# A change to a kernel

A Trainium2 kernel in Tile for eight cores. Each change is traced through the code before it is run; then its result is given, and at the end why.

## The inputs

From the reference program:

~~~python
kernel_name = 'mk_seq_preln_d1_jaxref_r8_046dd5'
~~~

The reference program's inputs, by name, type and shape, before any split over the cores:

~~~text
L0_attn_hidden_states: bfloat16 [8, 512, 256]
L0_attn_q_w: bfloat16 [2048, 256]
L0_attn_q_b: bfloat16 [2048]
L0_attn_k_w: bfloat16 [2048, 256]
L0_attn_k_b: bfloat16 [2048]
L0_attn_v_w: bfloat16 [2048, 256]
L0_attn_v_b: bfloat16 [2048]
L0_attn_a_w: bfloat16 [16, 256]
L0_attn_a_b: bfloat16 [16]
L0_attn_b_w: bfloat16 [16, 256]
L0_attn_b_b: bfloat16 [16]
L0_attn_og_w: bfloat16 [2048, 256]
L0_attn_o_w: bfloat16 [256, 2048]
L0_attn_o_b: bfloat16 [256]
L0_ffn_w_fc: bfloat16 [640, 256]
L0_ffn_w_proj: bfloat16 [256, 640]
~~~

## The kernel

This version passes the check below.

~~~python
import concourse.bass as bass
import concourse.tile as tile
from concourse import mybir
from concourse.masks import make_identity
F32 = mybir.dt.float32
BF16 = mybir.dt.bfloat16
AF = mybir.ActivationFunctionType
ALU = mybir.AluOpType
NH, D, H, L = 16, 128, 256, 512
NT = L // 128
HF = 640
NF = HF // 128
BLOCKS = [(0, 2), (2, 1), (3, 1)]
NB = len(BLOCKS)
LN_EPS = 1e-5
NORM_EPS2 = float(D) * 1e-24
def input_shard_spec():
    return {"L0_attn_hidden_states": (("core_a", "core_b", "hbm"), None, None)}
def kernel(tc, ins, outs):
    nc = tc.nc
    x_d = ins["L0_attn_hidden_states"][0]
    out_d = outs[0]
    import contextlib
    with contextlib.ExitStack() as es:
        cst = es.enter_context(tc.sbuf_pool(name="cst", bufs=1))
        wk = es.enter_context(tc.sbuf_pool(name="wk", bufs=4))
        ps = es.enter_context(tc.psum_pool(name="ps", bufs=6))
        psy = es.enter_context(tc.psum_pool(name="psy", bufs=2))
        dr = es.enter_context(tc.tile_pool(name="dr", bufs=1, space=bass.MemoryType.DRAM))
        def mm(shape, dtype=F32, name="mm"):
            return ps.tile(shape, dtype, tag="mm", name=name)
        ET = mybir.EngineType
        es.enter_context(tc.manual_schedule(engines={ET.PE, ET.Activation, ET.DVE, ET.Pool}))
        xt = cst.tile([128, NT, H], BF16, name="xt")
        xv = x_d.rearrange("(t p) f -> p t f", p=128)
        nc.sync.dma_start(out=xt[:, 0:2, :], in_=xv[:, 0:2, :])
        nc.scalar.dma_start(out=xt[:, 2:4, :], in_=xv[:, 2:4, :])
        qkb_row = cst.tile([32, D], BF16, name="qkb_row")
        nc.scalar.dma_start(out=qkb_row[0:16, :], in_=ins["L0_attn_q_b"][:].rearrange("(h d) -> h d", d=D))
        nc.scalar.dma_start(out=qkb_row[16:32, :], in_=ins["L0_attn_k_b"][:].rearrange("(h d) -> h d", d=D))
        wT = {}
        for nm in ("q", "k", "v", "og"):
            wT[nm] = cst.tile([128, 2, NH * D], BF16, name=f"w{nm}T")
        bwT = cst.tile([128, 2, NH], BF16, name="bwT")
        owT = cst.tile([128, NH, H], BF16, name="owT")
        fcT = cst.tile([128, 2, HF], BF16, name="fcT")
        pjT = cst.tile([128, NF, H], BF16, name="pjT")
        vb = cst.tile([128, NH * D], BF16, name="vb")
        ob = cst.tile([128, H], BF16, name="ob")
        bb = cst.tile([128, NH], BF16, name="bb")
        def wload(nm, g):
            sl = slice(g * 512, (g + 1) * 512)
            nc.sync.dma_start_transpose(out=wT[nm][:, :, sl], in_=ins[f"L0_attn_{nm}_w"][sl, :])
        wload("q", 0)
        wload("k", 0)
        nc.sync.dma_start_transpose(out=bwT[:], in_=ins["L0_attn_b_w"][:, :])
        nc.sync.dma_start(out=bb[:], in_=ins["L0_attn_b_b"][:].partition_broadcast(128))
        for g in range(1, 4):
            wload("q", g)
            wload("k", g)
        wload("v", 0)
        wload("og", 0)
        nc.sync.dma_start(out=vb[:], in_=ins["L0_attn_v_b"][:].partition_broadcast(128))
        nc.sync.dma_start_transpose(out=owT[:], in_=ins["L0_attn_o_w"][:, :])
        nc.sync.dma_start_transpose(out=fcT[:], in_=ins["L0_ffn_w_fc"][:, :])
        nc.sync.dma_start_transpose(out=pjT[:], in_=ins["L0_ffn_w_proj"][:, :])
        for g in range(1, 4):
            wload("og", g)
            wload("v", g)
        nc.sync.dma_start(out=ob[:], in_=ins["L0_attn_o_b"][:].partition_broadcast(128))
        wz = cst.tile([128, 512], BF16, name="wz")
        nc.vector.memset(wz[:], 0.0)
        eps_t = cst.tile([128, 1], F32, name="eps_t")
        nc.vector.memset(eps_t[:], LN_EPS)
        ones_c = cst.tile([128, 1], BF16, name="ones_c")
        nc.vector.memset(ones_c[:], 1.0)
        ones_f = cst.tile([128, 128], F32, name="ones_f")
        nc.vector.memset(ones_f[:], 1.0)
        dummy = cst.tile([128, 1], F32, name="dummy")
        nc.scalar.activation(dummy[:], eps_t[:], AF.Sqrt)
        ident = cst.tile([128, 128], BF16, name="ident")
        make_identity(nc, ident[:])
        mask = cst.tile([128, 128], BF16, name="mask")
        nc.gpsimd.memset(mask[:], 1.0)
        nc.gpsimd.affine_select(out=mask[:], in_=mask[:], compare_op=ALU.is_ge, fill=0.0, base=0,
                                pattern=[[1, 128]], channel_multiplier=-1)
        nc.gpsimd.memset(mask[0:64, 64:128], 0.0)
        wps = mm([128, 512], name="warm")
        def warm(n, cols=512):
            for _ in range(n):
                nc.tensor.matmul(wps[:, 0:cols], lhsT=wz[:, 0:128], rhs=wz[:, 0:cols], start=True, stop=True)
        warm(10)
        I32 = mybir.dt.int32
        def rsqrt_steps(eng, w, y, n, nm):
            ti = wk.tile([128, n], I32, name=f"nt{nm}", bufs=2)
            a = wk.tile([128, n], F32, name=f"na{nm}", bufs=2)
            eng.tensor_scalar(ti[:], w.bitcast(I32), 1, None, ALU.arith_shift_right)
            yield
            eng.tensor_scalar(y.bitcast(I32), ti[:], -1.0, 1597463007.0, ALU.mult, ALU.add)
            yield
            for _ in range(3):
                eng.tensor_tensor(a[:], y, y, ALU.mult)
                yield
                eng.scalar_tensor_tensor(a[:], a[:], -0.5, w, ALU.mult, ALU.mult)
                yield
                eng.scalar_tensor_tensor(y, a[:], 1.5, y, ALU.add, ALU.mult)
                yield
        def normalize(eng, dst, src, mean, rs):
            if eng == "act":
                nb = wk.tile([128, 1], F32, name="nb")
                nc.vector.scalar_tensor_tensor(nb[:], mean, -1.0, rs, ALU.mult, ALU.mult)
                nc.scalar.activation(dst, src, AF.Identity, scale=rs, bias=nb[:])
            else:
                eng.tensor_scalar(dst, src, mean, rs, ALU.subtract, ALU.mult)
        hsT = cst.tile([128, 2, L], BF16, name="hsT")
        mv1 = cst.tile([128, NT, 2], F32, name="mv1")
        rs1 = cst.tile([128, NT], F32, name="rs1")
        for half in range(2):
            for t in (2 * half, 2 * half + 1):
                st = wk.tile([128, 6], F32, name="st1")
                nc.vector.bn_stats(out=st[:], in_=xt[:, t, :])
                nc.vector.bn_aggr(out=mv1[:, t, :], in_=st[:])
            hl = slice(2 * half, 2 * half + 2)
            nc.scalar.activation(rs1[:, hl], mv1[:, hl, 1], AF.Sqrt, bias=eps_t[:])
        tps = []
        for half in range(2):
            hl = slice(2 * half, 2 * half + 2)
            nc.vector.reciprocal(rs1[:, hl], rs1[:, hl])
            for t in (2 * half, 2 * half + 1):
                hs = wk.tile([128, H], BF16, name="hs1")
                normalize("act" if t == 3 else nc.vector, hs[:], xt[:, t, :], mv1[:, t, 0:1], rs1[:, t:t + 1])
                tp = mm([128, 2, 128], BF16, name="tp1")
                for kb in range(2):
                    nc.tensor.transpose(tp[:, kb, :], hs[:, kb * 128:(kb + 1) * 128], ident[:])
                warm(1, 256)
                tps.append(tp)
        for t in (0, 1, 2, 3):
            dst = hsT[:, :, t * 128:(t + 1) * 128]
            if t == 3:
                nc.vector.tensor_copy(dst, tps[t][:])
            else:
                nc.scalar.copy(dst, tps[t][:])
        bps = mm([128, 32], BF16, name="bps")
        nc.tensor.transpose(bps[:], qkb_row[:], ident[0:32, 0:32])
        qkb = cst.tile([128, 32], F32, name="qkb")
        nc.vector.tensor_copy(qkb[:], bps[:])
        qT = cst.tile([128, NH, L], BF16, name="qT")
        kT = cst.tile([128, NH, L], BF16, name="kT")
        ssq = psy.tile([128, 2, 2, 8, NT], F32, name="ssq", tag="y")
        rn = cst.tile([128, 2, 2, 8, NT], F32, name="rn")
        rqd = dr.tile([64, 128], BF16, name="rqd")
        rqbc = cst.tile([128, NH * L], BF16, name="rqbc")
        sqs = {}
        K_ON_ACT = (4, 6, 7, 9, 11, 13, 15)
        Q_SQ_DVE = (3, 8, 13)
        def qk_proj(h):
            for j, (nm, dst) in enumerate((("q", qT), ("k", kT))):
                p = mm([128, L], name="qk")
                for kb in range(2):
                    nc.tensor.matmul(p[:], lhsT=wT[nm][:, kb, h * D:(h + 1) * D], rhs=hsT[:, kb, :],
                                     start=kb == 0, stop=kb == 1)
                bias = qkb[:, j * 16 + h:j * 16 + h + 1]
                if j == 1 and h not in K_ON_ACT:
                    nc.vector.tensor_scalar(dst[:, h, :], p[:], bias, None, ALU.add)
                else:
                    nc.scalar.activation(dst[:, h, :], p[:], AF.Identity, bias=bias)
                sq = wk.tile([128, L], BF16, name=f"sq{j}")
                eng = nc.gpsimd if j == 0 and h not in Q_SQ_DVE else nc.vector
                eng.tensor_tensor(sq[:], dst[:, h, :], dst[:, h, :], ALU.mult)
                sqs[h, j] = sq
        def qk_sums(h):
            for j in range(2):
                sq = sqs.pop((h, j))
                for t in range(NT):
                    nc.tensor.matmul(ssq[:, h // 8, j, h % 8, t:t + 1], lhsT=sq[:, t * 128:(t + 1) * 128],
                                     rhs=ones_c[:], start=True, stop=True)
        bz = cst.tile([128, NT, NH], F32, name="bz")
        beta = cst.tile([128, NH, NT], F32, name="beta")
        rkb = cst.tile([128, NH, NT], F32, name="rkb")
        def norm_steps(g):
            w = wk.tile([128, 64], F32, name="nw", bufs=2)
            nc.vector.tensor_scalar(w[:], ssq[:, g, :, :, :].rearrange("p a h t -> p (a h t)"), NORM_EPS2, None,
                                    ALU.max)
            yield
            y = rn[:, g, :, :, :].rearrange("p a h t -> p (a h t)")
            yield from rsqrt_steps(nc.vector, w[:], y, 64, "n")
            rqb = wk.tile([128, 32], BF16, name="rqb", bufs=2)
            nc.vector.tensor_copy(rqb[:], rn[:, g, 0, :, :].rearrange("p h t -> p (h t)"))
            yield
            rqp = mm([32, 128], BF16, name="rqp")
            nc.tensor.transpose(rqp[:], rqb[:], ident[:])
            nc.vector.tensor_tensor(rkb[:, g * 8:(g + 1) * 8, :], rn[:, g, 1, :, :],
                                    beta[:, g * 8:(g + 1) * 8, :], ALU.mult)
            yield
            rqs = wk.tile([32, 128], BF16, name="rqs", bufs=2)
            nc.vector.tensor_copy(rqs[:], rqp[:])
            nc.sync.dma_start(out=rqd[g * 32:(g + 1) * 32, :], in_=rqs[:])
            sl = slice(g * 8 * L, (g + 1) * 8 * L)
            src = rqd[g * 32:(g + 1) * 32, :].rearrange("a b -> (a b)")
            nc.sync.dma_start(out=rqbc[:, sl], in_=src.partition_broadcast(128))
            yield
        def beta_logits():
            bp = mm([128, NT, NH], name="bp")
            for t in range(NT):
                for kb in range(2):
                    nc.tensor.matmul(bp[:, t, :], lhsT=hsT[:, kb, t * 128:(t + 1) * 128], rhs=bwT[:, kb, :],
                                     start=kb == 0, stop=kb == 1)
            nc.vector.tensor_tensor(bz[:], bp[:], bb[:].unsqueeze(1).to_broadcast([128, NT, NH]), ALU.add)
        def betas():
            nc.scalar.activation(beta[:].rearrange("p h t -> p t h"), bz[:], AF.Softplus)
            nc.scalar.activation(dummy[:], eps_t[:], AF.Silu)
        tern = {}
        fsc = cst.tile([128, 1], F32, name="fsc")
        def tern_steps(w, nm):
            wf = w[:].rearrange("p a b -> p (a b)")
            n = wf.shape[1]
            C = n // 5
            ab = cst.tile([128, 5], F32, name=f"ab{nm}")
            for c in range(5):
                nc.vector.tensor_reduce(ab[:, c:c + 1], wf[:, c * C:(c + 1) * C], mybir.AxisListType.X, ALU.add,
                                        apply_absolute_value=True)
                yield
            p = mm([128, 5], name=f"abp{nm}")
            nc.tensor.matmul(p[:], lhsT=ones_f[:], rhs=ab[:], start=True, stop=True)
            s = cst.tile([128, 1], F32, name=f"abs{nm}")
            nc.vector.tensor_reduce(s[:], p[:], mybir.AxisListType.X, ALU.add)
            m = cst.tile([128, 1], F32, name=f"mean{nm}")
            nc.vector.tensor_scalar(m[:], s[:], 1.0 / (n * 128), 1e-5, ALU.mult, ALU.max)
            yield
            th = cst.tile([128, 2], F32, name=f"th{nm}")
            nc.vector.tensor_scalar(th[:, 0:1], m[:], 0.7, None, ALU.mult)
            nc.vector.tensor_scalar(th[:, 1:2], m[:], -0.7, None, ALU.mult)
            yield
            lo = cst.tile([128, n], BF16, name=f"lo{nm}")
            nc.vector.tensor_scalar(lo[:], wf, th[:, 1:2], None, ALU.is_lt)
            yield
            nc.vector.tensor_scalar(wf, wf, th[:, 0:1], None, ALU.is_gt)
            yield
            for c in range(5):
                cs = slice(c * C, (c + 1) * C)
                nc.gpsimd.tensor_tensor(wf[:, cs], wf[:, cs], lo[:, cs], ALU.subtract)
                yield
            tern[nm] = m
        def tern_all():
            yield from tern_steps(fcT, "fc")
            yield from tern_steps(pjT, "pj")
            nc.vector.tensor_tensor(fsc[:], tern["fc"][:], tern["fc"][:], ALU.mult)
            nc.vector.tensor_tensor(fsc[:], fsc[:], tern["pj"][:], ALU.mult)
            yield
        def pull(gens, n):
            while n and gens:
                try:
                    next(gens[0])
                    n -= 1
                except StopIteration:
                    gens.pop(0)
        side = []
        for h in range(NH + 2):
            if h < NH:
                qk_proj(h)
            if h >= 2:
                qk_sums(h - 2)
            if h == 1:
                beta_logits()
                betas()
            pull(side, 2)
            if h == 9:
                side.append(norm_steps(0))
        xo = cst.tile([128, NT, H], F32, name="xo")
        fin = cst.tile([128, NT, H], BF16, name="fin")
        hs2T = cst.tile([128, 2, L], BF16, name="hs2T")
        x1 = cst.tile([128, NT, H], F32, name="x1")
        items = [(b, h) for b in range(NB) for h in range(NH)]
        nk = len(items)
        vs, st2, ys = {}, {}, {}
        def v_piece(b, g, t):
            p = mm([128, 512], name="v")
            for kb in range(2):
                nc.tensor.matmul(p[:], lhsT=hsT[:, kb, t * 128:(t + 1) * 128],
                                 rhs=wT["v"][:, kb, g * 512:(g + 1) * 512], start=kb == 0, stop=kb == 1)
            v = wk.tile([128, 512], BF16, name="v_sb", bufs=8)
            nc.vector.tensor_tensor(v[:], p[:], vb[:, g * 512:(g + 1) * 512], ALU.add)
            vs[g, t] = v
        def stage_gs(k):
            b, h = items[k]
            t0, nt = BLOCKS[b]
            N = nt * 128
            gsp = mm([128, 2, N], name="gs")
            for kb in range(2):
                nc.tensor.matmul(gsp[:, 0, :], lhsT=wT["og"][:, kb, h * D:(h + 1) * D],
                                 rhs=hsT[:, kb, t0 * 128:t0 * 128 + N], start=kb == 0, stop=kb == 1)
            for i in range(nt):
                tsl = slice((t0 + i) * 128, (t0 + i + 1) * 128)
                nc.tensor.matmul(gsp[:, 1, i * 128:(i + 1) * 128], lhsT=kT[:, h, tsl], rhs=qT[:, h, tsl],
                                 start=True, stop=True)
            gs = wk.tile([128, N], BF16, name=f"gsb{nt}", bufs=6)
            nc.scalar.activation(gs[:], gsp[:, 0, :], AF.Silu)
            sc = wk.tile([128, nt, 128], BF16, name=f"sc{nt}", bufs=6)
            for i in range(nt):
                nc.scalar.activation(sc[:, i, :], gsp[:, 1, i * 128:(i + 1) * 128], AF.Copy,
                                     scale=rkb[:, h, t0 + i:t0 + i + 1])
            gr = wk.tile([128, N], BF16, name=f"gr{nt}", bufs=6)
            nc.gpsimd.tensor_tensor(gr[:], gs[:], rqbc[:, h * L + t0 * 128:h * L + t0 * 128 + N], ALU.mult)
            st2[k] = (sc, gr)
        def stage_pt(k):
            b, h = items[k]
            t0, nt = BLOCKS[b]
            sc, gr = st2[k]
            pt = wk.tile([128, nt, 128], BF16, name=f"pt{nt}", bufs=6)
            nc.vector.tensor_tensor(pt[:], sc[:], mask[:].unsqueeze(1).to_broadcast([128, nt, 128]), ALU.mult)
            st2[k] = (pt, gr)
        def stage_pv(k):
            b, h = items[k]
            t0, nt = BLOCKS[b]
            N = nt * 128
            pt, gr = st2[k]
            op = mm([128, N], name="o")
            for i in range(nt):
                nc.tensor.matmul(op[:, i * 128:(i + 1) * 128],
                                 lhsT=vs[h // 4, t0 + i][:, (h % 4) * D:(h % 4 + 1) * D],
                                 rhs=pt[:, i, :], start=True, stop=True)
            go = wk.tile([128, N], BF16, name=f"go{nt}", bufs=6)
            st2[k] = (op, gr, go)
        def stage_go(k):
            op, gr, go = st2[k]
            nc.vector.tensor_tensor(go[:], op[:], gr[:], ALU.mult)
        def stage_y(k):
            b, h = items[k]
            t0, nt = BLOCKS[b]
            go = st2.pop(k)[2]
            if h == 0:
                ys[b] = psy.tile([128, nt, H], F32, name="y", tag="y")
            for i in range(nt):
                nc.tensor.matmul(ys[b][:, i, :], lhsT=go[:, i * 128:(i + 1) * 128], rhs=owT[:, h, :],
                                 start=h == 0 and i == 0, stop=h == NH - 1, skip_group_check=True)
        every = [cst.tile([128, nt, 8, H], BF16, name=f"every{b}") for b, (t0, nt) in enumerate(BLOCKS)]
        def ffn_steps(b, last):
            t0, nt = BLOCKS[b]
            N = nt * 128
            for i in range(nt):
                nc.vector.tensor_tensor(x1[:, t0 + i, :], ys[b][:, i, :], xo[:, t0 + i, :], ALU.add)
                yield
            mv = wk.tile([128, nt, 2], F32, name="mv2", bufs=2)
            rs = wk.tile([128, nt], F32, name="rs2", bufs=2)
            for i in range(nt):
                st = wk.tile([128, 6], F32, name="st2", bufs=2)
                nc.vector.bn_stats(out=st[:], in_=x1[:, t0 + i, :])
                yield
                nc.vector.bn_aggr(out=mv[:, i, :], in_=st[:])
                yield
            if last:
                nc.scalar.activation(rs[:], mv[:, :, 1], AF.Sqrt, bias=eps_t[:])
                nc.vector.reciprocal(rs[:], rs[:])
            else:
                w = wk.tile([128, nt], F32, name="lw", bufs=2)
                nc.vector.tensor_scalar(w[:], mv[:, :, 1], LN_EPS, None, ALU.add)
                yield
                yield from rsqrt_steps(nc.vector, w[:], rs[:], nt, "l")
            for i in range(nt):
                t = t0 + i
                hs = wk.tile([128, H], BF16, name="hs2")
                normalize(nc.vector, hs[:], x1[:, t, :], mv[:, i, 0:1], rs[:, i:i + 1])
                yield
                tp = mm([128, 2, 128], BF16, name="tp2")
                for kb in range(2):
                    nc.tensor.transpose(tp[:, kb, :], hs[:, kb * 128:(kb + 1) * 128], ident[:])
                nc.vector.tensor_copy(hs2T[:, :, t * 128:(t + 1) * 128], tp[:])
                yield
            f = wk.tile([128, NF, N], BF16, name="f", bufs=2)
            for c in range(NF):
                fp = mm([128, N], name="fc")
                for kb in range(2):
                    nc.tensor.matmul(fp[:], lhsT=fcT[:, kb, c * 128:(c + 1) * 128],
                                     rhs=hs2T[:, kb, t0 * 128:t0 * 128 + N], start=kb == 0, stop=kb == 1)
                r = wk.tile([128, N], BF16, name="r")
                nc.scalar.activation(r[:], fp[:], AF.Relu)
                yield
                nc.vector.tensor_tensor(f[:, c, :], r[:], r[:], ALU.mult)
                yield
            for i in range(nt):
                t = t0 + i
                pp = mm([128, H], name="pj")
                for c in range(NF):
                    nc.tensor.matmul(pp[:], lhsT=f[:, c, i * 128:(i + 1) * 128], rhs=pjT[:, c, :],
                                     start=c == 0, stop=c == NF - 1)
                yield
                nc.vector.scalar_tensor_tensor(fin[:, t, :], pp[:], fsc[:], x1[:, t, :], ALU.mult, ALU.add)
                yield
            for i in range(nt):
                cc.remote_dma_broadcast_einops(every[b][:, i, :, :], fin[:, t0 + i, :], remote_sem=cc.sems[b],
                                               repeat="R p f -> S p R f")
            cc.wait_inc(cc.sems[b], 16 * nt, acquire=[every[b][:]])
            for i in range(nt):
                t = t0 + i
                nc.sync.dma_start(out=out_d[:, t * 128:(t + 1) * 128, :].rearrange("r p f -> p r f"),
                                  in_=every[b][:, i, :, :])
            yield
        vat = {}
        for b, (t0, nt) in enumerate(BLOCKS):
            for g in range(4):
                for i in range(nt):
                    vat.setdefault(b * NH + 4 * g - 4 + 2 * i, []).append((b, g, t0 + i))
        for k in sorted(k for k in vat if k < 0):
            for piece in vat[k]:
                v_piece(*piece)
            pull(side, 2)
        for k in range(3):
            stage_gs(k)
            pull(side, 3)
            if k >= 1:
                stage_pt(k - 1)
        side.append(norm_steps(1))
        side.append(tern_all())
        nc.gpsimd.tensor_tensor(xo[:], xt[:], ob[:].unsqueeze(1).to_broadcast([128, NT, H]), ALU.add)
        with tc.collective(replica_groups=[list(range(8))], shared_outs=[e[:] for e in every], sems=NB) as cc:
            YL = 1
            for k in range(nk + YL):
                if k < nk:
                    stage_pv(k)
                if k + 3 < nk:
                    stage_gs(k + 3)
                if k >= YL:
                    stage_y(k - YL)
                    b, h = items[k - YL]
                    if h == NH - 1 and b < NB - 1:
                        side.append(ffn_steps(b, False))
                if k + 2 < nk:
                    stage_pt(k + 2)
                pull(side, 1)
                if k < nk:
                    stage_go(k)
                for piece in vat.get(k, ()):
                    v_piece(*piece)
                pull(side, 2)
                if k == nk - 2:
                    nc.scalar.activation(dummy[:], eps_t[:], AF.Sqrt)
            pull(side, 10000)
            side.append(ffn_steps(NB - 1, True))
            pull(side, 10000)
~~~

## The check

Each version is built for the chip and then run in the instruction-level simulator with its race detector on. The run must end, and the outputs must be finite and agree with the reference within bounds. A version can fail by a data race, a semaphore race, a deadlock, NaN or inf, wrong values, a read of memory that it has not written, or a refusal by the build. The simulator fills memory that was never written with NaN and refuses most reads of bytes that still belong to an earlier tile. Tile gives a tile its slot at its first write; tiles of one tag take their slots in the order in which the code first writes them, while other ready work may be reordered; a deadlock over slots is found when the kernel is built.

## Change 1, to the kernel above

~~~diff
--- before.py
+++ after.py
@@ -10,7 +10,7 @@
 NT = L // 128
 HF = 640
 NF = HF // 128
-BLOCKS = [(0, 2), (2, 1), (3, 1)]
+BLOCKS = [(0, 2), (2, 2)]
 NB = len(BLOCKS)
 LN_EPS = 1e-5
 NORM_EPS2 = float(D) * 1e-24
@@ -24,13 +24,13 @@
     with contextlib.ExitStack() as es:
         cst = es.enter_context(tc.sbuf_pool(name="cst", bufs=1))
         wk = es.enter_context(tc.sbuf_pool(name="wk", bufs=4))
-        ps = es.enter_context(tc.psum_pool(name="ps", bufs=6))
+        ps = es.enter_context(tc.psum_pool(name="ps", bufs=3))
         psy = es.enter_context(tc.psum_pool(name="psy", bufs=2))
         dr = es.enter_context(tc.tile_pool(name="dr", bufs=1, space=bass.MemoryType.DRAM))
         def mm(shape, dtype=F32, name="mm"):
             return ps.tile(shape, dtype, tag="mm", name=name)
         ET = mybir.EngineType
-        es.enter_context(tc.manual_schedule(engines={ET.PE, ET.Activation, ET.DVE, ET.Pool}))
+        es.enter_context(tc.manual_schedule(engines={ET.PE, ET.Activation, ET.DVE, ET.Pool, ET.SP}))
         xt = cst.tile([128, NT, H], BF16, name="xt")
         xv = x_d.rearrange("(t p) f -> p t f", p=128)
         nc.sync.dma_start(out=xt[:, 0:2, :], in_=xv[:, 0:2, :])
@@ -51,9 +51,13 @@
         def wload(nm, g):
             sl = slice(g * 512, (g + 1) * 512)
             nc.sync.dma_start_transpose(out=wT[nm][:, :, sl], in_=ins[f"L0_attn_{nm}_w"][sl, :])
+        def wrest(nm):
+            dst, src = {"ow": (owT, "L0_attn_o_w"), "fc": (fcT, "L0_ffn_w_fc"), "pj": (pjT, "L0_ffn_w_proj"),
+                        "bw": (bwT, "L0_attn_b_w")}[nm]
+            nc.sync.dma_start_transpose(out=dst[:], in_=ins[src][:, :])
         wload("q", 0)
         wload("k", 0)
-        nc.sync.dma_start_transpose(out=bwT[:], in_=ins["L0_attn_b_w"][:, :])
+        wrest("bw")
         nc.sync.dma_start(out=bb[:], in_=ins["L0_attn_b_b"][:].partition_broadcast(128))
         for g in range(1, 4):
             wload("q", g)
@@ -61,13 +65,10 @@
         wload("v", 0)
         wload("og", 0)
         nc.sync.dma_start(out=vb[:], in_=ins["L0_attn_v_b"][:].partition_broadcast(128))
-        nc.sync.dma_start_transpose(out=owT[:], in_=ins["L0_attn_o_w"][:, :])
-        nc.sync.dma_start_transpose(out=fcT[:], in_=ins["L0_ffn_w_fc"][:, :])
-        nc.sync.dma_start_transpose(out=pjT[:], in_=ins["L0_ffn_w_proj"][:, :])
-        for g in range(1, 4):
-            wload("og", g)
-            wload("v", g)
-        nc.sync.dma_start(out=ob[:], in_=ins["L0_attn_o_b"][:].partition_broadcast(128))
+        late = [lambda: wrest("ow"), lambda: (wload("og", 1), wload("v", 1), wrest("fc")),
+                lambda: (wrest("pj"), wload("og", 2), wload("v", 2)),
+                lambda: (wload("og", 3), wload("v", 3),
+                         nc.sync.dma_start(out=ob[:], in_=ins["L0_attn_o_b"][:].partition_broadcast(128)))]
         wz = cst.tile([128, 512], BF16, name="wz")
         nc.vector.memset(wz[:], 0.0)
         eps_t = cst.tile([128, 1], F32, name="eps_t")
@@ -80,11 +81,12 @@
         nc.scalar.activation(dummy[:], eps_t[:], AF.Sqrt)
         ident = cst.tile([128, 128], BF16, name="ident")
         make_identity(nc, ident[:])
-        mask = cst.tile([128, 128], BF16, name="mask")
+        mask = cst.tile([128, 64], BF16, name="mask")
         nc.gpsimd.memset(mask[:], 1.0)
-        nc.gpsimd.affine_select(out=mask[:], in_=mask[:], compare_op=ALU.is_ge, fill=0.0, base=0,
-                                pattern=[[1, 128]], channel_multiplier=-1)
-        nc.gpsimd.memset(mask[0:64, 64:128], 0.0)
+        for c in range(2):
+            half = mask[c * 64:(c + 1) * 64, :]
+            nc.gpsimd.affine_select(out=half, in_=half, compare_op=ALU.is_ge, fill=0.0, base=0,
+                                    pattern=[[1, 64]], channel_multiplier=-1)
         wps = mm([128, 512], name="warm")
         def warm(n, cols=512):
             for _ in range(n):
@@ -146,58 +148,67 @@
         nc.vector.tensor_copy(qkb[:], bps[:])
         qT = cst.tile([128, NH, L], BF16, name="qT")
         kT = cst.tile([128, NH, L], BF16, name="kT")
-        ssq = psy.tile([128, 2, 2, 8, NT], F32, name="ssq", tag="y")
-        rn = cst.tile([128, 2, 2, 8, NT], F32, name="rn")
+        ssq = psy.tile([128, 4, 2, 4, NT], F32, name="ssq", tag="y")
+        rn = cst.tile([128, 4, 2, 4, NT], F32, name="rn")
         rqd = dr.tile([64, 128], BF16, name="rqd")
-        rqbc = cst.tile([128, NH * L], BF16, name="rqbc")
+        rqbc = cst.tile([128, NH, L], BF16, name="rqbc")
         sqs = {}
-        K_ON_ACT = (4, 6, 7, 9, 11, 13, 15)
-        Q_SQ_DVE = (3, 8, 13)
+        K_ON_DVE = (0, 1, 2, 3, 5, 8, 11, 14)
+        Q_SQ_DVE = (4, 7, 9, 12, 15)
+        def qk_banks(h):
+            if h % 3 == 0:
+                t = ps.tile([128, 2, 512], F32, tag="op", name="qk2", bufs=1)
+                return t[:, 0, :], t[:, 1, :]
+            if h % 3 == 1:
+                return mm([128, L], name="qk")[:], mm([128, L], name="qk")[:]
+            return mm([128, L], name="qk")[:], ps.tile([128, L], F32, tag="S", name="qks", bufs=1)[:]
         def qk_proj(h):
-            for j, (nm, dst) in enumerate((("q", qT), ("k", kT))):
-                p = mm([128, L], name="qk")
+            for j, (nm, dst, p) in enumerate(zip("qk", (qT, kT), qk_banks(h))):
                 for kb in range(2):
-                    nc.tensor.matmul(p[:], lhsT=wT[nm][:, kb, h * D:(h + 1) * D], rhs=hsT[:, kb, :],
+                    nc.tensor.matmul(p, lhsT=wT[nm][:, kb, h * D:(h + 1) * D], rhs=hsT[:, kb, :],
                                      start=kb == 0, stop=kb == 1)
                 bias = qkb[:, j * 16 + h:j * 16 + h + 1]
-                if j == 1 and h not in K_ON_ACT:
-                    nc.vector.tensor_scalar(dst[:, h, :], p[:], bias, None, ALU.add)
+                if j == 1 and h in K_ON_DVE:
+                    nc.vector.tensor_scalar(dst[:, h, :], p, bias, None, ALU.add)
                 else:
-                    nc.scalar.activation(dst[:, h, :], p[:], AF.Identity, bias=bias)
+                    nc.scalar.activation(dst[:, h, :], p, AF.Identity, bias=bias)
+            for j in range(2):
+                dst = (qT, kT)[j]
                 sq = wk.tile([128, L], BF16, name=f"sq{j}")
                 eng = nc.gpsimd if j == 0 and h not in Q_SQ_DVE else nc.vector
                 eng.tensor_tensor(sq[:], dst[:, h, :], dst[:, h, :], ALU.mult)
                 sqs[h, j] = sq
         def qk_sums(h):
-            for j in range(2):
+            for j in (1, 0):
                 sq = sqs.pop((h, j))
                 for t in range(NT):
-                    nc.tensor.matmul(ssq[:, h // 8, j, h % 8, t:t + 1], lhsT=sq[:, t * 128:(t + 1) * 128],
+                    nc.tensor.matmul(ssq[:, h // 4, j, h % 4, t:t + 1], lhsT=sq[:, t * 128:(t + 1) * 128],
                                      rhs=ones_c[:], start=True, stop=True)
         bz = cst.tile([128, NT, NH], F32, name="bz")
         beta = cst.tile([128, NH, NT], F32, name="beta")
         rkb = cst.tile([128, NH, NT], F32, name="rkb")
         def norm_steps(g):
-            w = wk.tile([128, 64], F32, name="nw", bufs=2)
+            w = wk.tile([128, 32], F32, name="nw", bufs=2)
             nc.vector.tensor_scalar(w[:], ssq[:, g, :, :, :].rearrange("p a h t -> p (a h t)"), NORM_EPS2, None,
                                     ALU.max)
             yield
             y = rn[:, g, :, :, :].rearrange("p a h t -> p (a h t)")
-            yield from rsqrt_steps(nc.vector, w[:], y, 64, "n")
-            rqb = wk.tile([128, 32], BF16, name="rqb", bufs=2)
+            yield from rsqrt_steps(nc.vector, w[:], y, 32, "n")
+            rqb = wk.tile([128, 16], BF16, name="rqb", bufs=2)
             nc.vector.tensor_copy(rqb[:], rn[:, g, 0, :, :].rearrange("p h t -> p (h t)"))
-            yield
-            rqp = mm([32, 128], BF16, name="rqp")
+            nc.vector.tensor_tensor(rkb[:, g * 4:(g + 1) * 4, :], rn[:, g, 1, :, :],
+                                    beta[:, g * 4:(g + 1) * 4, :], ALU.mult)
+            yield 2
+            rqp = mm([16, 128], BF16, name="rqp")
             nc.tensor.transpose(rqp[:], rqb[:], ident[:])
-            nc.vector.tensor_tensor(rkb[:, g * 8:(g + 1) * 8, :], rn[:, g, 1, :, :],
-                                    beta[:, g * 8:(g + 1) * 8, :], ALU.mult)
-            yield
-            rqs = wk.tile([32, 128], BF16, name="rqs", bufs=2)
+            yield 2
+            rqs = wk.tile([16, 128], BF16, name="rqs", bufs=2)
             nc.vector.tensor_copy(rqs[:], rqp[:])
-            nc.sync.dma_start(out=rqd[g * 32:(g + 1) * 32, :], in_=rqs[:])
-            sl = slice(g * 8 * L, (g + 1) * 8 * L)
-            src = rqd[g * 32:(g + 1) * 32, :].rearrange("a b -> (a b)")
-            nc.sync.dma_start(out=rqbc[:, sl], in_=src.partition_broadcast(128))
+            nc.sync.dma_start(out=rqd[g * 16:(g + 1) * 16, :], in_=rqs[:])
+            src = rqd[g * 16:(g + 1) * 16, :].rearrange("a b -> (a b)")
+            nc.sync.dma_start(out=rqbc[:, g * 4:(g + 1) * 4, :].rearrange("p h l -> p (h l)"),
+                              in_=src.partition_broadcast(128))
+            late.pop(0)()
             yield
         def beta_logits():
             bp = mm([128, NT, NH], name="bp")
@@ -215,15 +226,19 @@
             wf = w[:].rearrange("p a b -> p (a b)")
             n = wf.shape[1]
             C = n // 5
-            ab = cst.tile([128, 5], F32, name=f"ab{nm}")
-            for c in range(5):
-                nc.vector.tensor_reduce(ab[:, c:c + 1], wf[:, c * C:(c + 1) * C], mybir.AxisListType.X, ALU.add,
-                                        apply_absolute_value=True)
-                yield
-            p = mm([128, 5], name=f"abp{nm}")
+            lo = cst.tile([128, n], BF16, name=f"lo{nm}")
+            ab = cst.tile([128, 4], F32, name=f"ab{nm}")
+            for c in range(4):
+                cs = slice(c * n // 4, (c + 1) * n // 4)
+                nc.scalar.activation(lo[:, cs], wf[:, cs], AF.Abs, accum_out=ab[:, c:c + 1])
+                yield
+            yield 2
+            p = mm([128, 4], name=f"abp{nm}")
             nc.tensor.matmul(p[:], lhsT=ones_f[:], rhs=ab[:], start=True, stop=True)
+            yield 2
             s = cst.tile([128, 1], F32, name=f"abs{nm}")
             nc.vector.tensor_reduce(s[:], p[:], mybir.AxisListType.X, ALU.add)
+            yield
             m = cst.tile([128, 1], F32, name=f"mean{nm}")
             nc.vector.tensor_scalar(m[:], s[:], 1.0 / (n * 128), 1e-5, ALU.mult, ALU.max)
             yield
@@ -231,7 +246,6 @@
             nc.vector.tensor_scalar(th[:, 0:1], m[:], 0.7, None, ALU.mult)
             nc.vector.tensor_scalar(th[:, 1:2], m[:], -0.7, None, ALU.mult)
             yield
-            lo = cst.tile([128, n], BF16, name=f"lo{nm}")
             nc.vector.tensor_scalar(lo[:], wf, th[:, 1:2], None, ALU.is_lt)
             yield
             nc.vector.tensor_scalar(wf, wf, th[:, 0:1], None, ALU.is_gt)
@@ -247,193 +261,243 @@
             nc.vector.tensor_tensor(fsc[:], tern["fc"][:], tern["fc"][:], ALU.mult)
             nc.vector.tensor_tensor(fsc[:], fsc[:], tern["pj"][:], ALU.mult)
             yield
-        def pull(gens, n):
-            while n and gens:
-                try:
-                    next(gens[0])
-                    n -= 1
-                except StopIteration:
-                    gens.pop(0)
         side = []
-        for h in range(NH + 2):
-            if h < NH:
-                qk_proj(h)
-            if h >= 2:
-                qk_sums(h - 2)
-            if h == 1:
-                beta_logits()
-                betas()
-            pull(side, 2)
-            if h == 9:
-                side.append(norm_steps(0))
+        def pull(n):
+            for _ in range(n):
+                for one in list(side):
+                    if one[1]:
+                        one[1] -= 1
+                        continue
+                    try:
+                        one[1] = next(one[0]) or 0
+                        break
+                    except StopIteration:
+                        side.remove(one)
+        def add(gen):
+            side.append([gen, 0])
         xo = cst.tile([128, NT, H], F32, name="xo")
         fin = cst.tile([128, NT, H], BF16, name="fin")
         hs2T = cst.tile([128, 2, L], BF16, name="hs2T")
         x1 = cst.tile([128, NT, H], F32, name="x1")
-        items = [(b, h) for b in range(NB) for h in range(NH)]
-        nk = len(items)
-        vs, st2, ys = {}, {}, {}
-        def v_piece(b, g, t):
+        items = [(b, g) for b in range(NB) for g in range(4)]
+        nj = len(items)
+        vs, mrs, scs, pts, gss, ops, gos, ys = {}, {}, {}, {}, {}, {}, {}, {}
+        def v_piece(J, i):
+            b, g = items[J]
+            t = BLOCKS[b][0] + i
             p = mm([128, 512], name="v")
             for kb in range(2):
                 nc.tensor.matmul(p[:], lhsT=hsT[:, kb, t * 128:(t + 1) * 128],
                                  rhs=wT["v"][:, kb, g * 512:(g + 1) * 512], start=kb == 0, stop=kb == 1)
-            v = wk.tile([128, 512], BF16, name="v_sb", bufs=8)
+            v = wk.tile([128, 512], BF16, name="v_sb", bufs=4)
             nc.vector.tensor_tensor(v[:], p[:], vb[:, g * 512:(g + 1) * 512], ALU.add)
-            vs[g, t] = v
-        def stage_gs(k):
-            b, h = items[k]
-            t0, nt = BLOCKS[b]
+            vs[J, i] = v
+        def mr(J):
+            b, g = items[J]
+            t0 = BLOCKS[b][0]
+            m = wk.tile([128, 4, 2, 64], BF16, name="mr", bufs=3)
+            for t in range(2):
+                nc.gpsimd.tensor_tensor(
+                    m[:, :, t, :], mask[:].unsqueeze(1).to_broadcast([128, 4, 64]),
+                    rkb[:, g * 4:g * 4 + 4, t0 + t].unsqueeze(2).to_broadcast([128, 4, 64]), ALU.mult)
+            mrs[J] = m
+        def stage_s(J):
+            b, g = items[J]
+            t0 = BLOCKS[b][0]
+            sp = ps.tile([128, 4, 2, 64], F32, tag="S", name="S", bufs=1)
+            for hh in range(4):
+                for t in range(2):
+                    for c in range(2):
+                        tk = slice((t0 + t) * 128 + c * 64, (t0 + t) * 128 + c * 64 + 64)
+                        nc.tensor.matmul(sp[c * 64:(c + 1) * 64, hh, t, :], lhsT=kT[:, g * 4 + hh, tk],
+                                         rhs=qT[:, g * 4 + hh, tk], start=True, stop=True, skip_group_check=True)
+            sc = wk.tile([128, 512], BF16, name="sc", bufs=2)
+            nc.scalar.copy(sc[:], sp[:].rearrange("p h t i -> p (h t i)"))
+            scs[J] = sc
+        def stage_pt(J):
+            pt = wk.tile([128, 4, 2, 64], BF16, name="pt", bufs=2)
+            nc.vector.tensor_tensor(pt[:].rearrange("p h t i -> p (h t i)"), scs.pop(J)[:],
+                                    mrs.pop(J)[:].rearrange("p h t i -> p (h t i)"), ALU.mult)
+            pts[J] = pt
+        def stage_pv(J):
+            pt = pts.pop(J)
+            op = ps.tile([128, 2, 4, 2, 64], F32, tag="op", name="op", bufs=1)
+            for hh in range(4):
+                for t in range(2):
+                    for c in range(2):
+                        nc.tensor.matmul(op[:, c, hh, t, :],
+                                         lhsT=vs[J, t][c * 64:(c + 1) * 64, hh * D:(hh + 1) * D],
+                                         rhs=pt[c * 64:(c + 1) * 64, hh, t, :], start=True, stop=True,
+                                         skip_group_check=True)
+            ops[J] = op
+        def stage_og(J, pr, eng):
+            b, g = items[J]
+            t0 = BLOCKS[b][0]
+            p = mm([128, 2, 256], name="og")
+            h0 = g * 4 + pr * 2
+            for hh in range(2):
+                for kb in range(2):
+                    nc.tensor.matmul(p[:, hh, :], lhsT=wT["og"][:, kb, (h0 + hh) * D:(h0 + hh + 1) * D],
+                                     rhs=hsT[:, kb, t0 * 128:t0 * 128 + 256], start=kb == 0, stop=kb == 1)
+            gs = wk.tile([128, 2, 256], BF16, name="gs", bufs=2)
+            nc.scalar.activation(gs[:], p[:], AF.Silu)
+            gss[J, pr] = gs
+        def stage_gr(J, pr, eng):
+            b, g = items[J]
+            t0 = BLOCKS[b][0]
+            h0 = g * 4 + pr * 2
+            gr = wk.tile([128, 2, 256], BF16, name="gr", bufs=4)
+            eng.tensor_tensor(gr[:], gss[J, pr][:], rqbc[:, h0:h0 + 2, t0 * 128:t0 * 128 + 256], ALU.mult)
+            gss[J, pr] = gr
+        def stage_go(J, pr):
+            go = wk.tile([128, 4, 2, 64], BF16, name="go", bufs=4)
+            src = ops[J][:, :, pr * 2:pr * 2 + 2, :, :].rearrange("p c h t i -> p (h t) c i")
+            gr = gss.pop((J, pr))[:].rearrange("p h (t c i) -> p (h t) c i", t=2, c=2)
+            nc.vector.tensor_tensor(go[:], src, gr, ALU.mult)
+            gos[J, pr] = go
+        def stage_y(J, pr):
+            b, g = items[J]
+            go = gos.pop((J, pr))
+            if g == 0 and pr == 0:
+                ys[b] = psy.tile([128, 2, H], F32, name="y", tag="y")
+            for hh in range(2):
+                h = g * 4 + pr * 2 + hh
+                for t in range(2):
+                    nc.tensor.matmul(ys[b][:, t, :], lhsT=go[:, hh * 2 + t, :, :].rearrange("p c i -> p (c i)"),
+                                     rhs=owT[:, h, :], start=h == 0 and t == 0, stop=h == NH - 1,
+                                     skip_group_check=True)
+        every = [cst.tile([128, nt, 8, H], BF16, name=f"every{b}") for b, (t0, nt) in enumerate(BLOCKS)]
+        def xo_steps():
+            for t in range(NT):
+                nc.gpsimd.tensor_tensor(xo[:, t, :], xt[:, t, :], ob[:], ALU.add)
+                yield
+        def send(b, i):
+            t = BLOCKS[b][0] + i
+            cc.remote_dma_broadcast_einops(every[b][:, i, :, :], fin[:, t, :], remote_sem=cc.sems[t],
+                                           repeat="R p f -> S p R f")
+            cc.wait_inc(cc.sems[t], 16, acquire=[every[b][:, i, :, :]])
+            nc.sync.dma_start(out=out_d[:, t * 128:(t + 1) * 128, :].rearrange("r p f -> p r f"),
+                              in_=every[b][:, i, :, :])
+        def ffn_steps(b, tiles, last):
+            t0 = BLOCKS[b][0]
+            nt = len(tiles)
             N = nt * 128
-            gsp = mm([128, 2, N], name="gs")
-            for kb in range(2):
-                nc.tensor.matmul(gsp[:, 0, :], lhsT=wT["og"][:, kb, h * D:(h + 1) * D],
-                                 rhs=hsT[:, kb, t0 * 128:t0 * 128 + N], start=kb == 0, stop=kb == 1)
-            for i in range(nt):
-                tsl = slice((t0 + i) * 128, (t0 + i + 1) * 128)
-                nc.tensor.matmul(gsp[:, 1, i * 128:(i + 1) * 128], lhsT=kT[:, h, tsl], rhs=qT[:, h, tsl],
-                                 start=True, stop=True)
-            gs = wk.tile([128, N], BF16, name=f"gsb{nt}", bufs=6)
-            nc.scalar.activation(gs[:], gsp[:, 0, :], AF.Silu)
-            sc = wk.tile([128, nt, 128], BF16, name=f"sc{nt}", bufs=6)
-            for i in range(nt):
-                nc.scalar.activation(sc[:, i, :], gsp[:, 1, i * 128:(i + 1) * 128], AF.Copy,
-                                     scale=rkb[:, h, t0 + i:t0 + i + 1])
-            gr = wk.tile([128, N], BF16, name=f"gr{nt}", bufs=6)
-            nc.gpsimd.tensor_tensor(gr[:], gs[:], rqbc[:, h * L + t0 * 128:h * L + t0 * 128 + N], ALU.mult)
-            st2[k] = (sc, gr)
-        def stage_pt(k):
-            b, h = items[k]
-            t0, nt = BLOCKS[b]
-            sc, gr = st2[k]
-            pt = wk.tile([128, nt, 128], BF16, name=f"pt{nt}", bufs=6)
-            nc.vector.tensor_tensor(pt[:], sc[:], mask[:].unsqueeze(1).to_broadcast([128, nt, 128]), ALU.mult)
-            st2[k] = (pt, gr)
-        def stage_pv(k):
-            b, h = items[k]
-            t0, nt = BLOCKS[b]
-            N = nt * 128
-            pt, gr = st2[k]
-            op = mm([128, N], name="o")
-            for i in range(nt):
-                nc.tensor.matmul(op[:, i * 128:(i + 1) * 128],
-                                 lhsT=vs[h // 4, t0 + i][:, (h % 4) * D:(h % 4 + 1) * D],
-                                 rhs=pt[:, i, :], start=True, stop=True)
-            go = wk.tile([128, N], BF16, name=f"go{nt}", bufs=6)
-            st2[k] = (op, gr, go)
-        def stage_go(k):
-            op, gr, go = st2[k]
-            nc.vector.tensor_tensor(go[:], op[:], gr[:], ALU.mult)
-        def stage_y(k):
-            b, h = items[k]
-            t0, nt = BLOCKS[b]
-            go = st2.pop(k)[2]
-            if h == 0:
-                ys[b] = psy.tile([128, nt, H], F32, name="y", tag="y")
-            for i in range(nt):
-                nc.tensor.matmul(ys[b][:, i, :], lhsT=go[:, i * 128:(i + 1) * 128], rhs=owT[:, h, :],
-                                 start=h == 0 and i == 0, stop=h == NH - 1, skip_group_check=True)
-        every = [cst.tile([128, nt, 8, H], BF16, name=f"every{b}") for b, (t0, nt) in enumerate(BLOCKS)]
-        def ffn_steps(b, last):
-            t0, nt = BLOCKS[b]
-            N = nt * 128
-            for i in range(nt):
-                nc.vector.tensor_tensor(x1[:, t0 + i, :], ys[b][:, i, :], xo[:, t0 + i, :], ALU.add)
-                yield
+            c0 = (t0 + tiles[0]) * 128
             mv = wk.tile([128, nt, 2], F32, name="mv2", bufs=2)
             rs = wk.tile([128, nt], F32, name="rs2", bufs=2)
-            for i in range(nt):
+            for n, i in enumerate(tiles):
+                t = t0 + i
+                nc.vector.tensor_tensor(x1[:, t, :], ys[b][:, i, :], xo[:, t, :], ALU.add)
+                yield
                 st = wk.tile([128, 6], F32, name="st2", bufs=2)
-                nc.vector.bn_stats(out=st[:], in_=x1[:, t0 + i, :])
-                yield
-                nc.vector.bn_aggr(out=mv[:, i, :], in_=st[:])
+                nc.vector.bn_stats(out=st[:], in_=x1[:, t, :])
+                yield
+                nc.vector.bn_aggr(out=mv[:, n, :], in_=st[:])
                 yield
             if last:
                 nc.scalar.activation(rs[:], mv[:, :, 1], AF.Sqrt, bias=eps_t[:])
+                yield
                 nc.vector.reciprocal(rs[:], rs[:])
+                yield
             else:
                 w = wk.tile([128, nt], F32, name="lw", bufs=2)
                 nc.vector.tensor_scalar(w[:], mv[:, :, 1], LN_EPS, None, ALU.add)
                 yield
                 yield from rsqrt_steps(nc.vector, w[:], rs[:], nt, "l")
-            for i in range(nt):
+            for n, i in enumerate(tiles):
                 t = t0 + i
                 hs = wk.tile([128, H], BF16, name="hs2")
-                normalize(nc.vector, hs[:], x1[:, t, :], mv[:, i, 0:1], rs[:, i:i + 1])
-                yield
+                normalize(nc.vector, hs[:], x1[:, t, :], mv[:, n, 0:1], rs[:, n:n + 1])
+                yield 2
                 tp = mm([128, 2, 128], BF16, name="tp2")
                 for kb in range(2):
                     nc.tensor.transpose(tp[:, kb, :], hs[:, kb * 128:(kb + 1) * 128], ident[:])
-                nc.vector.tensor_copy(hs2T[:, :, t * 128:(t + 1) * 128], tp[:])
-                yield
+                yield 1
+                nc.scalar.copy(hs2T[:, :, t * 128:(t + 1) * 128], tp[:])
+                yield
+            yield 2
             f = wk.tile([128, NF, N], BF16, name="f", bufs=2)
             for c in range(NF):
                 fp = mm([128, N], name="fc")
                 for kb in range(2):
                     nc.tensor.matmul(fp[:], lhsT=fcT[:, kb, c * 128:(c + 1) * 128],
-                                     rhs=hs2T[:, kb, t0 * 128:t0 * 128 + N], start=kb == 0, stop=kb == 1)
+                                     rhs=hs2T[:, kb, c0:c0 + N], start=kb == 0, stop=kb == 1)
                 r = wk.tile([128, N], BF16, name="r")
                 nc.scalar.activation(r[:], fp[:], AF.Relu)
                 yield
                 nc.vector.tensor_tensor(f[:, c, :], r[:], r[:], ALU.mult)
                 yield
-            for i in range(nt):
+            yield 2
+            for n, i in enumerate(tiles):
                 t = t0 + i
                 pp = mm([128, H], name="pj")
                 for c in range(NF):
-                    nc.tensor.matmul(pp[:], lhsT=f[:, c, i * 128:(i + 1) * 128], rhs=pjT[:, c, :],
+                    nc.tensor.matmul(pp[:], lhsT=f[:, c, n * 128:(n + 1) * 128], rhs=pjT[:, c, :],
                                      start=c == 0, stop=c == NF - 1)
-                yield
+                yield 1
                 nc.vector.scalar_tensor_tensor(fin[:, t, :], pp[:], fsc[:], x1[:, t, :], ALU.mult, ALU.add)
-                yield
-            for i in range(nt):
-                cc.remote_dma_broadcast_einops(every[b][:, i, :, :], fin[:, t0 + i, :], remote_sem=cc.sems[b],
-                                               repeat="R p f -> S p R f")
-            cc.wait_inc(cc.sems[b], 16 * nt, acquire=[every[b][:]])
-            for i in range(nt):
-                t = t0 + i
-                nc.sync.dma_start(out=out_d[:, t * 128:(t + 1) * 128, :].rearrange("r p f -> p r f"),
-                                  in_=every[b][:, i, :, :])
-            yield
-        vat = {}
-        for b, (t0, nt) in enumerate(BLOCKS):
-            for g in range(4):
-                for i in range(nt):
-                    vat.setdefault(b * NH + 4 * g - 4 + 2 * i, []).append((b, g, t0 + i))
-        for k in sorted(k for k in vat if k < 0):
-            for piece in vat[k]:
-                v_piece(*piece)
-            pull(side, 2)
-        for k in range(3):
-            stage_gs(k)
-            pull(side, 3)
-            if k >= 1:
-                stage_pt(k - 1)
-        side.append(norm_steps(1))
-        side.append(tern_all())
-        nc.gpsimd.tensor_tensor(xo[:], xt[:], ob[:].unsqueeze(1).to_broadcast([128, NT, H]), ALU.add)
-        with tc.collective(replica_groups=[list(range(8))], shared_outs=[e[:] for e in every], sems=NB) as cc:
-            YL = 1
-            for k in range(nk + YL):
-                if k < nk:
-                    stage_pv(k)
-                if k + 3 < nk:
-                    stage_gs(k + 3)
-                if k >= YL:
-                    stage_y(k - YL)
-                    b, h = items[k - YL]
-                    if h == NH - 1 and b < NB - 1:
-                        side.append(ffn_steps(b, False))
-                if k + 2 < nk:
-                    stage_pt(k + 2)
-                pull(side, 1)
-                if k < nk:
-                    stage_go(k)
-                for piece in vat.get(k, ()):
-                    v_piece(*piece)
-                pull(side, 2)
-                if k == nk - 2:
+                send(b, i)
+                yield
+        for h in range(NH + 2):
+            if h < NH:
+                qk_proj(h)
+            pull(3)
+            if h >= 2:
+                qk_sums(h - 2)
+                if (h - 2) % 4 == 3:
+                    add(norm_steps((h - 2) // 4))
+            if h == 1:
+                beta_logits()
+                betas()
+            if h == NH - 4:
+                mr(0)
+            if h == NH - 3:
+                v_piece(0, 0)
+            if h == NH - 2:
+                v_piece(0, 1)
+            if h == NH - 1:
+                stage_og(0, 0, nc.gpsimd)
+                mr(1)
+            pull(3)
+        stage_s(0)
+        stage_gr(0, 0, nc.gpsimd)
+        stage_og(0, 1, nc.vector)
+        stage_pt(0)
+        stage_gr(0, 1, nc.vector)
+        add(xo_steps())
+        add(tern_all())
+        with tc.collective(replica_groups=[list(range(8))], shared_outs=[e[:] for e in every], sems=NT) as cc:
+            for J in range(nj):
+                more = J + 1 < nj
+                if more:
+                    stage_s(J + 1)
+                stage_pv(J)
+                stage_go(J, 0)
+                pull(2)
+                stage_go(J, 1)
+                if more:
+                    stage_og(J + 1, 0, nc.gpsimd)
+                    stage_gr(J + 1, 0, nc.gpsimd)
+                    v_piece(J + 1, 0)
+                    pull(3)
+                    stage_pt(J + 1)
+                stage_y(J, 0)
+                pull(3)
+                if more:
+                    v_piece(J + 1, 1)
+                    pull(2)
+                    stage_og(J + 1, 1, nc.vector)
+                    stage_gr(J + 1, 1, nc.vector)
+                else:
                     nc.scalar.activation(dummy[:], eps_t[:], AF.Sqrt)
-            pull(side, 10000)
-            side.append(ffn_steps(NB - 1, True))
-            pull(side, 10000)
+                if J + 2 < nj:
+                    mr(J + 2)
+                pull(3)
+                stage_y(J, 1)
+                pull(3)
+                if J == 3:
+                    add(ffn_steps(0, (0, 1), False))
+            pull(10000)
+            add(ffn_steps(1, (0,), True))
+            add(ffn_steps(1, (1,), True))
+            pull(10000)
~~~

### Trace

1. The diff in order.
- `BLOCKS` becomes two blocks of two tiles, so `items` has 8 entries.
- `ps` goes to `bufs=3`, with new tags "op" and "S" at `bufs=1`.
- `ET.SP` joins the manual schedule, so SP follows code order.
- `wrest` and the list `late` postpone the loads of owT, fcT, pjT, og/v groups 1 to 3 and `ob`.
- `mask` becomes [128, 64].
- `ssq` and `rn` are regrouped in four groups of four heads; `rqbc` becomes 3-D; `qk_banks` rotates over mm, "op" and "S".
- `norm_steps` works on 32 columns, yields delays and ends with `late.pop(0)()`.
- `tern_steps` uses `AF.Abs` with `accum_out`.
- `pull` and `add` honour delays.
- New stages `mr`, `stage_s`, `stage_pt`, `stage_pv`, `stage_og`, `stage_gr`, `stage_go`, `stage_y`.
- `xo_steps` replaces the single xo instruction; `send` uses one semaphore per tile, `sems=NT`; the driver loop is new.

2. PSUM space. The mm tag takes 3 banks. "op" is [128, 2, 512] F32, 4096 bytes, so 2 banks. "S" is 4*2*64*4 = 2048 bytes, 1 bank. psy takes 2: `ssq` is 4*2*4*4*4 = 512 bytes, and y is 2*256*4 = 2048. The sum is 8 of 8, so it fits.

3. Do the 64-partition matmuls collide? In `stage_s` the contraction is the full 128 rows and the output goes to `sp[c * 64:(c + 1) * 64, ...]`: two column tiles, in different quadrants of one bank. In `stage_pv` the contraction is 64 rows, so c=0 and c=1 are different row tiles. The Trainium skill's PSUM page warns that different row tiles may not write one bank at the same time. Here `op[:, c, hh, t, :]` has a c stride of 4*2*64*4 = 2048 bytes, so c picks the bank. Closed by that index.

4. Legality of new operands. `mr` reads `mask` and `rkb`, both SBUF, on gpsimd. `stage_gr` on gpsimd or vector reads `gss` and `rqbc`, both SBUF. `stage_go` has one PSUM input, `ops[J]`, and runs on vector. In its view "p (h t) c i", h has step 128 and t step 64, so they merge. The `xo_steps` operands are SBUF. Nothing is illegal.

5. The postponed loads now need their trace positions. Dependencies follow the order in which the code issues accesses, so each load must be issued before its first reader. One `norm_steps` generator, counted in calls of next: call 1 is the max; `rsqrt_steps` yields 2 + 3*3 = 11 times, calls 2 to 12; call 13 does rqb and rkb and ends in `yield 2`; call 14 does the transpose and ends in `yield 2`; call 15 does the DMAs and `late.pop(0)()`. In pull iterations for a generator at the head: 1 to 13 active, 14 and 15 delay, 16 active, 17 and 18 delay, 19 active. So the late load is issued in iteration 19.

6. Trips of the h loop, with two `pull(3)` per trip and `add` between them. norm(0) is added at h=5: 3 iterations there, 9 after h=6, 15 after h=7, and iteration 19 falls in the second pull of h=8. norm(1), added at h=9, ends at h=12. norm(2), added at h=13, ends at h=16. norm(3), added at h=17, gets only 3 iterations before the loop ends.

7. Readers of late loads 0 to 2. `late[0]` is owT, first read by `stage_y(0, 0)`; issued at h=8. `late[1]` holds og 1, v 1 and fcT; `stage_og(1, 0, ...)` runs in J=0, after h=12. `late[2]` holds pjT, og 2 and v 2; issued at h=16, before J=1. These are in order.

8. `late[3]` holds og 3, v 3 and ob. After the h loop the code runs `add(xo_steps())` and `add(tern_all())`, so side is [norm(3), xo, tern]. In J=0 the pulls are 2, 3, 3, 2, 3, 3, sixteen in all: norm(3) iterations 4-5, 6-8, 9-11, 12-13, 14-16, 17-19. og 3 and v 3 are first read in J=2, after iteration 19; fine.

9. Does xo wait for ob? In `pull`, a head with `one[1]` nonzero is decremented and `continue` goes on to the next generator. Iteration 13 sets norm(3) to 2. Iteration 14 lowers it to 1 and goes on to xo, which issues `nc.gpsimd.tensor_tensor(xo[:, t, :], xt[:, t, :], ob[:], ALU.add)` for t=0. Iteration 15 issues t=1. Iteration 16 is norm(3)'s transpose. Iterations 17 and 18 issue t=2 and t=3. Iteration 19 issues the ob load.

10. Is ob written anywhere earlier? The early `nc.sync.dma_start(out=ob[:], ...)` is removed by the diff, and the only remaining writer is the fourth lambda. `cst.tile` alone writes nothing. So all four xo adds read ob before any write to it; the later load can only be ordered after those reads. This holds on every schedule, since the order of issue is fixed by Python. Finding: a read of memory never written.

11. The remaining places. `mr(0)` at h=12 follows norm(0)'s rkb; `mr(1)` at h=15 follows norm(1)'s call 13; `mr(3)` in J=1 follows iteration 13. rqbc for group 3 is first read in J=2. In the psy tag, ssq, y0 and y1 rotate over two slots, and y1 comes after norm(3)'s read of ssq. tern reads fcT and pjT after their loads. Each `send` has its own semaphore `cc.sems[t]` with one `wait_inc` of 16; the inner workings of cc are not printed.

12. Weighing. The certain fault is ob read by xo in iterations 14, 15, 17 and 18 ahead of its load in iteration 19. It would appear as a refused read of unwritten memory; NaN in the output would be the consequence if the read went on. A refusal when the read tile has no slot is a lesser possibility. The forecast is a failure by reading unwritten memory.

Verdict before the run: it reads memory that it has not written, or goes out of bounds (chance of passing: 4 in 100).

### Result

The version read memory that it had not written, or went out of bounds.

~~~text
concourse.bass_interp.WorkerFailure: Worker process crashed during simulation: 1 (exit code 1), 2 (exit code 1), 3 (exit code 1), 4 (exit code 1), 5 (exit code 1), 6 (exit code 1), 7 (exit code 1), 8 (exit code 1)
Worker 1 raised RuntimeError: Attempt to read data for sbuf tensor ob_125 (id: 17) accessed memory that's uninitialized
(The other workers' errors are in this exception's `raised`, and on stderr.)
~~~

## Trying a fix

Steps 9 and 10 already found it: the unwritten `ob_125` in the message is `ob`, whose only load sits in the fourth lambda, behind the `xo_steps` adds. All eight workers stop there. The load must be issued earlier; the third lambda, at h=16, keeps it postponed.

~~~diff
--- before.py
+++ after.py
@@ -67,7 +67,7 @@
         nc.sync.dma_start(out=vb[:], in_=ins["L0_attn_v_b"][:].partition_broadcast(128))
         late = [lambda: wrest("ow"), lambda: (wload("og", 1), wload("v", 1), wrest("fc")),
-                lambda: (wrest("pj"), wload("og", 2), wload("v", 2)),
-                lambda: (wload("og", 3), wload("v", 3),
-                         nc.sync.dma_start(out=ob[:], in_=ins["L0_attn_o_b"][:].partition_broadcast(128)))]
+                lambda: (wrest("pj"), wload("og", 2), wload("v", 2),
+                         nc.sync.dma_start(out=ob[:], in_=ins["L0_attn_o_b"][:].partition_broadcast(128))),
+                lambda: (wload("og", 3), wload("v", 3))]
         wz = cst.tile([128, 512], BF16, name="wz")
         nc.vector.memset(wz[:], 0.0)
~~~

The third late load is issued at h=16, before `add(xo_steps())`, so all four adds are ordered after the write of `ob`. Group 3 of og and v still loads at the end of J=0, ahead of J=2. No tile or PSUM bank is added. The remaining risk is a second fault hidden behind the first, in the collective or the new 64-row matmuls. Chance of passing: 83 in 100.

The patched version failed with a data race.

~~~text
   bass_rust.RaceCondition: Serialization hazard on a cycle of cores: each core sends the next a remote DMA, all can be in flight at once, and on each core one crossbar transpose can be in flight together with the DMA that arrives and the one it sends.
   core 0 > core 1: I-707 (complete once core 1's semaphore $255 >= 12); core 1's transpose I-813 (complete once core 1's semaphore $108 >= 80)
   core 1 > core 0: I-707 (complete once core 0's semaphore $255 >= 14); core 0's transpose I-813 (complete once core 0's semaphore $108 >= 80)
~~~

### A second try, on top of the first

The uninitialized read of `ob` is gone, so the first fault is cured and one that it hid now shows. The message gives each core, 0 and 1, a remote DMA I-707 to the other (`$255` at 12 and 14) and a transpose I-813 (`$108` at 80). By its number, I-707 is likely a ready signal from entering `tc.collective`; I-813, 106 numbers later, is likely og 3 or v 3. Their lambda, begun by change 1 as the last of `late`, runs at norm(3)'s iteration 19, in the last pull of J=0, inside the `with`. The kernel before issued every transpose ahead of it. A repair can do so again: a transpose issued first is finished before this core's signal leaves, which breaks the cycle. Running the last lambda after the h loop keeps it postponed; `norm_steps` then needs a guard. No other transpose load follows the entry.

~~~diff
--- before.py
+++ after.py
@@ -209,5 +209,6 @@
             nc.sync.dma_start(out=rqbc[:, g * 4:(g + 1) * 4, :].rearrange("p h l -> p (h l)"),
                               in_=src.partition_broadcast(128))
-            late.pop(0)()
+            if late:
+                late.pop(0)()
             yield
         def beta_logits():
@@ -465,4 +466,5 @@
         stage_pt(0)
         stage_gr(0, 1, nc.vector)
+        late.pop(0)()
         add(xo_steps())
         add(tern_all())
~~~

Three lambdas have run by h=16, so the explicit call takes the fourth and norm(3) finds `late` empty. All 20 transposing loads then precede the collective, and the later sends come after them too, as in the first kernel. The loads write parts of `wT` that nothing has read, so SP gains no circular wait. What remains is a third hidden fault, or a signal that is not ordered behind the transposes. Chance of passing: 86 in 100.

The patched version passed the check.

The first run shows the `ob` read cured, and the second that issuing group 3 ahead of `tc.collective` removes the reported cycle; the patched version was not run on a chip. The patch cures both. It gives up issuing og 3 and v 3 during J=0 and puts them ahead of norm(3)'s `rqd` DMAs on SP. The first cause's "All eight workers stop there" says too much: only Worker 1's read is shown. Naming I-707 a ready signal guesses at the unprinted `cc`.

## Why change 1 failed

Dependencies follow issue order, so a load issued after its readers is held behind them and cannot feed them. Before change 1 the `ob` load stood in the preamble, ahead of the single `xo` add. On a chip the adds would take whatever bytes lie in that SBUF range, so the residual could not be relied on.

The second fault has another rule: the Trainium skill's page "Debugging Trainium Hangs" says that remote writes and crossbar transposes that can be in flight together round a cycle of cores can hang the DMA rings. The preamble protected these lines too, since it issued every transpose before `tc.collective` opened.

The trace in hindsight. Steps 9 and 10 hold and decided the first failure. The message settles the open choice in step 12 between an unwritten read and a refusal for want of a slot, since the run reached the read. Step 12's NaN in the output was not run. Step 8 places the iteration that issues og 3 and v 3 inside J=0 and checks it against their readers; the second fault turned on the same iteration, measured against the opening of the collective. Step 11 left the inside of `cc` open, and the patched version's pass does not show it either.

To carry over. When a load is moved into a deferred callback run by an interleaved generator, count the scheduler's iterations, including the ones where a delay lets the next generator run, and check that the load is issued before every reader. If it transposes, check also that it cannot be in flight together with the remote writes that the core sends and receives; issuing it before the collective opens was enough here.
